# A change to a kernel

A Trainium2 kernel in raw Bass. Each change is traced through the code before it is run; then its result is given, and at the end why.

## The inputs

From the reference program:

~~~python
kernel_name = 'mk_gnn_resnorm_d2_gnn_r8_81a827'
~~~

The reference program's inputs, by name, type and shape:

~~~text
x: float32 [6250, 128]
src: int32 [100000]
dst: int32 [100000]
edge_attr_128: float32 [100000, 128]
edge_type_100: int32 [100000]
L0_gnn_fc_w: float32 [512, 128]
L0_gnn_attn: float32 [100, 4, 128]
L1_gnn_W: float32 [128, 128]
L1_gnn_b: float32 [128]
L1_gnn_a1_w: float32 [128]
L1_gnn_a1_b: float32 [1]
L1_gnn_a2_w: float32 [128]
L1_gnn_a2_b: float32 [1]
~~~

## The kernel

This version passes the check below. Parts that the changes do not touch are left out, as marked.

~~~python
from contextlib import ExitStack
import concourse.bass as bass
from concourse import mybir
ALU = mybir.AluOpType
ACT = mybir.ActivationFunctionType
AX = mybir.AxisListType
F32 = mybir.dt.float32
BF16 = mybir.dt.bfloat16
I32 = mybir.dt.int32
U16 = mybir.dt.uint16
F16 = mybir.dt.float16
F32R = mybir.dt.float32r
P = 128
N = 6250
E = 100000
NP = P * -(-N // P)
BN = 122
BMUL, BSHIFT = 2149, 18
NS = -(-N // BN)
NX = NS * BN
NLAST = N - (NS - 1) * BN
PMAIN = 112
CHUNKS = [(q, min(q + 8, NS)) for q in range(0, NS, 8)]
RUNS = [(0, 32), (32, 44), (44, NS)]
EARLY = RUNS[1][1]
TAIL = 48
BY_DVE = [q for q in range(NS) if (q % 4 == 3 if q < RUNS[0][1] else q % 2 == 1)]
BY_ACT = [q for q in range(NS) if q not in BY_DVE]
HC = 4
HCHUNKS = NS // HC
TG = 4
X_DVE = 3
GE = TG * P
G0 = 4 * -(-E // (4 * GE))
EP = G0 * GE
T0 = G0 * TG
HALF = T0 // 2
G1 = 8 * -(-(G0 + NS) // 8)
G1_LEAST = 8 * -(-G0 // 8)
T1 = G1 * TG
W = 64
NREL, NH = 100, 4
D4 = NH * P
SLOTS = 4
S1 = 8
LAG = 5
AHEAD = 5
I1_FIRST = G1_LEAST - 2 * 8 + AHEAD
D1 = 4
HROW = P + 2
HX = P + 3
OROW = P + 1
BIG = 1.0e30
SLOPE0, SLOPE1, EPS = 0.2, 0.01, 1e-5
J = 32
PARTS3 = 3
RSLOTS = 4
RLAG = 3
CH = -(-T1 // P)
NEAR_W = 5
NEAR_FIRST = 11
NEAR_PER = 4
NEAR_BACK = 0
NEAR_N = CH * P // (NEAR_PER * TG)
TS = CH * P * P
TRASH = 2 * TS
MAX_PASSES = max(-(-NP // W), GE // J)
PASS_IN = 16 * TG * G0 // SLOTS
PASS_SC = 16 * G0 // SLOTS
PAIR_BITS = 10
OH_ACT = list(range(5, NS, 6))
LOW_BITS = 12
def build(nc, x, x_t, e, src_pg, dst_pg, dst_g, rel_g, fcT, attn, WT, Wn, b, a1, a1b, a2, a2b, out):
    with ExitStack() as ctx:
        def sb(name, shape, dt=F32):
            return ctx.enter_context(nc.sbuf_tensor(name, shape, dt))
        def sem(name):
            return ctx.enter_context(nc.semaphore(name))
        def sems(name, n):
            return [sem(f"{name}{i}") for i in range(n)]
        base_dram = nc.dram_tensor("base_dram", (2, G0), I32).ap()
        table = nc.dram_tensor("sorted_edges", (TRASH + NS * J, 1), F32).ap()
        h_dram = nc.dram_tensor("h_rows", (NX + 1, HROW), F32).ap()
        h_blocks = h_dram[0:NX, :].rearrange("(b p) k -> p b k", p=BN)
        near_dram = nc.dram_tensor("near_records", (NEAR_N, P), I32).ap()
        near_row = near_dram.rearrange("m r -> (m r)")
        far_dram = nc.dram_tensor("far_rows", ((NEAR_N + 1) * P, HROW), F32).ap()
        loc_dram = nc.dram_tensor("sorted_sources", (TS // GE, GE), BF16).ap()
        iota_i = sb("iota_i", [P, 2 * P], I32)
        iota_row = sb("iota_row", [P, P])
        iota_ci = sb("iota_ci", [P, 1], I32)
        iota_col = sb("iota_col", [P, 1])
        neg_col = sb("neg_col", [P, 1])
        ident = sb("ident", [P, P])
        ident_b = sb("ident_b", [P, P], BF16)
        tri = sb("tri", [P, P])
        tri_b = sb("tri_b", [P, P], BF16)
        tri_high = sb("tri_high", [P, P], BF16)
        pair_col = sb("pair_col", [P, NS // 2], BF16)
        odd_b = sb("odd_b", [P, T0], BF16)
        neg_row = sb("neg_row", [P, NS])
        sel = sb("sel", [P, 2 * NS - 1], BF16)
        ones = sb("ones", [P, P])
        neg_big = sb("neg_big", [P, 1])
        eps_col = sb("eps_col", [P, 1])
        fc_sb = sb("fc_sb", [P, D4])
        at_p = sb("at_p", [NREL, 2, D4], F32R)
        w_out = sb("w_out", [P, P])
        wt_sb = sb("wt_sb", [P, HX])
# ... lines 110 to 162 left out
        msg = room[:, e_end:].rearrange("p (s u k) -> p s u k", s=2, u=TG)
        rel_sb = sb("rel_sb", [NREL, 2, GE], I32)
        rel_abs = sb("rel_abs", [NREL, GE])
        rel_oh = sb("rel_oh", [NREL, 2, GE], F32R)
        boh = sb("boh", [P, 2, TG, NS])
        joh = sb("joh", [P, 2, TG, J])
# ... lines 169 to 210 left out
        near_raw, near_dst = [w_flat[:, 2 * GE + j * P:2 * GE + (j + 1) * P].bitcast(I32) for j in (NEAR_W, NEAR_W + 1)]
        near_off, far_off = [rel_abs[:, j * NEAR_PER * NEAR_N:(j + 1) * NEAR_PER * NEAR_N].bitcast(I32) for j in range(2)]
        near_off_v, far_off_v = [f.rearrange("p (m c) -> p m c", c=NEAR_PER)[:, :, NEAR_PER - 1] for f in (near_off, far_off)]
        near_at = S1 * GE // 2 + SLOTS * GE
        near_bf, near_lo, near_in, near_b, far_idx = [
            accT[:, near_at + j * NEAR_N:near_at + (j + 1) * NEAR_N] for j in range(5)]
        spare = e_end + HROW
        near_pw, far_n = room[:, spare:spare + NEAR_W], room[:, spare + NEAR_W:spare + NEAR_W + 1]
        trips, far_col = [room[:, spare + NEAR_W + j:spare + NEAR_W + j + 1].bitcast(I32) for j in (1, 2)]
        near_b, far_idx = near_b.bitcast(I32), far_idx.bitcast(I32)
        neg_near = accT[:, near_at + 5 * NEAR_N:near_at + 13 * NEAR_N].rearrange("p (m w) -> p m w", w=8)
        near_gap = boh[:, :, :, :].rearrange("p s u k -> p (s u k)").bitcast(BF16)[:, 0:NEAR_W * P].rearrange(
            "p (w r) -> p w r", w=NEAR_W)
        loc_b = hs[:, :, :].rearrange("p a k -> p (a k)")[:, GE:GE + CH * P // 2].bitcast(BF16)
        loc_row = z[:, 1, :, :].rearrange("p a k -> p (a k)").bitcast(BF16).rearrange("p (s k) -> p s k", s=RSLOTS)
        at_f, at_r = z_flat[0:NREL, 0:D4], z_flat[0:NREL, D4:2 * D4]
        pos = [y_flat[:, 0:T0], z_flat[:, 0:T0]]
        hs_flat = hs[:, :, :].rearrange("p a k -> p (a k)")
# ... lines 229 to 234 left out
        both = z_flat[:, 0:CH * P].bitcast(I32)
        near_sd = sd.rearrange("p (m r) -> p m r", r=NEAR_PER * TG)[:, :, NEAR_PER * TG - 1]
        near_both = both.rearrange("p (m r) -> p m r", r=NEAR_PER * TG)[:, :, NEAR_PER * TG - 1]
        msg_flat = msg[:, :, :, :].rearrange("p s u k -> p (s u k)")
# ... lines 239 to 242 left out
        before = accT[0:NS, 2 * GE:2 * GE + T0]
# ... lines 244 to 254 left out
        FP = [ctx.enter_context(nc.psum_tensor(f"FP{i}", [P, 2, 512], F32)) for i in range(2)]
        WP = [ctx.enter_context(nc.psum_tensor(f"WP{i}", [P, 512], F32)) for i in range(2)]
        def turned(q):
            return FP[q // HC % 2][0:BN, 0, q % HC * P:(q % HC + 1) * P]
        def h_raw(q):
            bank = (FP[q // HC % 2][0:BN, 1, :], WP[q // HC % 2][0:BN, :])[q % HC // 2]
            return bank[:, q % 2 * HX:(q % 2 + 1) * HX]
        EPS_T = ctx.enter_context(nc.psum_tensor("EP", [P, 512], F32))
        AP_ = ctx.enter_context(nc.psum_tensor("AP", [P, 512], F32))
        def rows_of(k):
            return FP[k % 2][:, 0, :]
        def back_of(k):
            return (EPS_T[:, 0:2 * TG * PARTS3], FP[0][:, 1, 0:2 * TG * PARTS3])[k % 2]
        near_p = WP[1][:, 0:HROW]
        def is_near(g):
            return g % NEAR_PER == NEAR_PER - 1 and g >= NEAR_FIRST
        def near_count(g):
            return g - (NEAR_FIRST - NEAR_PER)
        def sums_of(k):
            return (AP_[:, 0:OROW], FP[1][:, 1, 0:OROW])[k % 2]
# ... lines 275 to 329 left out
        sp_turn = sem("sp_turn")
# ... lines 331 to 353 left out
        near_out, near_loaded, far_loaded = e_in[0], e_in[1], e_in[2]
# ... lines 355 to 408 left out
        NLOADS = 12
        def pass_count(eng):
            eng.wait_ge(s_passes, 1)
            return eng.value_load(passes[0:1, 0:1], min_val=1, max_val=MAX_PASSES)
        def group_count(eng):
            eng.wait_ge(s_count, 1)
            return eng.value_load(more_groups[0:1, 0:1], min_val=0, max_val=G1 - G1_LEAST)
        def landed(g, k):
            return 16 * TG + (g - k) * (6 if is_near(k + 2 * S1) else 8)
        def trip_count(eng):
            eng.wait_ge(s_trips, 1)
            return eng.value_load(trips[0:1, 0:1], min_val=1, max_val=NEAR_N)
        def meet(eng, p):
            eng.sem_inc(pass_end, 1)
            eng.wait_ge(pass_go, p + 1)
            eng.sem_inc(meet_turn, 1)
        block = ctx.enter_context(nc.Block())
        @block.sync
        def _(sp):
# ... lines 428 to 454 left out
            def group(g, k, lead):
                if not lead:
                    sp.wait_ge(f_done, 2 * (g - SLOTS + 1))
                sp.dma_start(e_sb[:, k % SLOTS, :, :],
                             e[bass.ds(g * P, P), :].rearrange("p (u k) -> p u k", u=TG)).then_inc(e_in[k % SLOTS], 16)
                if k >= 2 or not lead:
                    sp.wait_ge(rel_absd, g - 1)
                sp.dma_start(rel_sb[:, k % 2, :],
                             rel_g[bass.ds(g, 1), :].to_broadcast([NREL, GE])).then_inc(rel_in[k % 2], 16)
            with sp.Fori(0, pass_count(sp)) as p:
                for k in range(SLOTS):
# ... lines 466 to 468 left out
                for k in range(SLOTS):
                    sp.wait_ge(sc_in[k], PASS_SC * (p + 1))
                    sp.sem_inc(sp_turn, 1)
                sp.wait_ge(pass_end, 4)
                for signal in (*pass_sems, pass_end):
                    sp.sem_clear(signal)
                sp.sem_inc(pass_go, 1)
            for side_of in range(2):
                sp.dma_start(tab[:, side_of, :].rearrange("p (c r) -> p c r", r=P),
                             table[side_of * TS:(side_of + 1) * TS, :].rearrange("(c p r) k -> p c (r k)", p=P, r=P)
                             ).then_inc(s_srt, 16)
            def sources(g, k, lead):
                if not lead:
                    sp.wait_ge(mT_ready, g - RSLOTS + 1)
                sp.dma_start(loc_row[:, k % RSLOTS, :],
                             loc_dram[bass.ds(g, 1), :].to_broadcast([P, GE])).then_inc(loc_in[k % RSLOTS], 16)
            for c in range(HCHUNKS):
                sp.wait_ge(n_hb, HC * (c + 1))
                sp.dma_start(h_blocks[0:PMAIN, HC * c:HC * (c + 1), :],
                             h_sb[0:PMAIN, HC * c:HC * (c + 1), 0:HROW]).then_inc(h_out, 16)
                if c == HCHUNKS // 2:
                    sp.wait_ge(s_loc, 1)
                    sp.dma_start(loc_dram.rearrange("g (u r) -> (g u) r", r=P).rearrange("(c p) r -> p c r", p=P),
                                 loc_b.rearrange("p (c r) -> p c r", r=P)).then_inc(loc_out, 16)
                    sp.dma_start(near_dram.rearrange("(c a) r -> a c r", c=CH),
                                 loc_i[NEAR_PER * TG - 1:P:NEAR_PER * TG, :].rearrange("p (c r) -> p c r", r=P)).then_inc(near_out, 16)
            sp.wait_ge(loc_out, 16)
            sp.wait_ge(near_out, 16)
            for k in range(RSLOTS):
                sources(k, k, True)
            n_trips = trip_count(sp)
            sp.sem_inc(far_put, 16)
            with sp.Fori(0, n_trips) as j:
                sp.wait_ge(far_landed, j * 16 + 16)
                sp.dma_start(far_dram[bass.ds(j * P + P, P), :], far_got).then_inc(far_put, 16)
                sp.wait_ge(far_put, j * 16 + 32)
                sp.sem_inc(sp_turn, 1)
            def near_records(g):
                if not isinstance(g, int) or g > NEAR_FIRST:
                    sp.wait_ge(near_shifted, g - NEAR_FIRST)
                sp.dma_start(near_raw[0:BN, :],
                             near_row[bass.ds((g - (NEAR_PER - 1)) * (P // NEAR_PER), P)].rearrange("(o r) -> o r", o=1)
                             .to_broadcast([BN, P])).then_inc(near_loaded, 16)
            def far_row(g):
                r = sp.value_load(far_off[0:1, bass.ds(g, 1)], min_val=0, max_val=NEAR_N * P)
                if not isinstance(g, int) or g > NEAR_FIRST:
                    sp.wait_ge(near_added, g - NEAR_FIRST)
                sp.dma_start(far_rows, far_dram[bass.ds(r, P), :]).then_inc(far_loaded, 16)
            def near_loads(g, k, base):
                if is_near(base + k + 2):
                    near_records(g + 2)
                if is_near(base + k - NEAR_BACK):
                    far_row(g - NEAR_BACK)
            more = group_count(sp)
            for g in range(RSLOTS, G1_LEAST - S1):
                sources(g, g % S1, False)
                near_loads(g, g % S1, g - g % S1)
            with sp.Fori(G1_LEAST - S1, sp.snap(more + (G1_LEAST - S1 + 1)), S1) as i:
                for k in range(S1):
                    sources(i + k, k, False)
                    near_loads(i + k, k, G1_LEAST - S1)
            sp.wait_ge(h_out, 16 * HCHUNKS)
            sp.wait_ge(h_small, 16 * HCHUNKS)
            for q0, q1 in CHUNKS:
                full = min(q1, NS - 1)
                sp.wait_ge(fin_act, sum(q < q1 for q in BY_ACT))
                sp.wait_ge(fin_dve, sum(q < q1 for q in BY_DVE))
                sp.dma_start(out[q0 * BN:full * BN, :].rearrange("(b p) k -> p b k", p=BN)[0:PMAIN, :, :],
                             xn[0:PMAIN, q0:full, :]).then_inc(s_out, 16)
            sp.dma_start(out[(NS - 1) * BN:N, :], xn[0:NLAST, NS - 1, :]).then_inc(s_out, 16)
            sp.wait_ge(s_out, 16 * (len(CHUNKS) + 1))
        @block.gpsimd
        def _(pool):
            pool.iota(iota_i[:, :], pattern=[[1, 2 * P]], base=0, channel_multiplier=0).then_inc(s_iota, 1)
            pool.iota(iota_ci[:, :], pattern=[[0, 1]], base=0, channel_multiplier=1).then_inc(s_iota, 1)
            pool.memset(zero, 0.0).then_inc(s_clear, 1)
            pool.memset(one_row[:, :], 1.0).then_inc(s_clear, 1)
            pool.memset(off[:, :], 0.0).then_inc(s_clear, 1)
            pool.memset(pos[0], 0.0).then_inc(s_clear, 1)
            pool.memset(s1t[:, :], 0.0).then_inc(s_clear, 1)
            pool.wait_ge(s_const, 2)
            pool.memset(pos[1], 0.0).then_inc(s_clear, 1)
            pool.wait_ge(s_filled, 48)
            def group(g, k, lead):
                if not lead:
                    pool.wait_ge(agg_done, g - SLOTS + 1)
                    pool.sem_inc(pool_turn, 1)
                for u in range(TG):
                    pool.indirect_dma_start(xg[:, k, u, 0:P], None, x[:, :], bass.IndirectOffsetOnAxis(
                        ap=pk[:, g, u:u + 1], axis=0)).then_inc(xg_in[k], 16)
            def scatter(g, k, lead):
                pool.wait_ge(r_copied, g + 1)
                if k:
                    pool.wait_ge(sc_in[k - 1], PASS_SC * p + 16 + (g - k) * 4)
                elif not lead:
                    pool.wait_ge(sc_in[SLOTS - 1], PASS_SC * p + g * 4)
                pool.sem_inc(pool_turn, 1)
                pool.indirect_dma_start(table[:, :], bass.IndirectOffsetOnAxis(ap=spot_i[:, g:g + 1], axis=0),
                                        runs[:, k, :], None).then_inc(sc_in[k], 16)
            with pool.Fori(0, pass_count(pool)) as p:
                for k in range(SLOTS):
                    group(k, k, True)
                    if k >= RLAG:
                        scatter(k - RLAG, k - RLAG, True)
                for g in range(SLOTS, G0):
                    group(g, g % SLOTS, False)
                    scatter(g - RLAG, (g - RLAG) % SLOTS, False)
# ... lines 576 to 588 left out
            def group1(g, k, lead):
                if not lead:
                    pool.wait_ge(step_done, g - S1 + 5)
                    pool.sem_inc(pool_turn, 1)
                for u in range(TG - is_near(g)):
                    pool.indirect_dma_start(hg[k][:, u, :], None, h_dram[:, :], bass.IndirectOffsetOnAxis(
                        ap=sd[:, g * TG + u:g * TG + u + 1], axis=0)).then_inc(g_in[k], 16)
            def late_group1(g, k):
                pool.wait_ge(i1_ready, g - (I1_FIRST - 1))
                pool.wait_ge(step_done, g - S1 + 5)
                pool.sem_inc(pool_turn, 1)
                for u in range(TG - is_near(k + 2 * S1)):
                    pool.indirect_dma_start(hg[k][:, u, :], None, h_dram[:, :], bass.IndirectOffsetOnAxis(
                        ap=idx1[:, k, u:u + 1], axis=0)).then_inc(g_in[k], 16)
            more = group_count(pool)
            for k in range(S1):
                group1(k, k, True)
                if k == 1:
                    n_trips = trip_count(pool)
                    with pool.Fori(0, n_trips) as j:
                        pool.wait_ge(far_picked, j + 1)
                        pool.sem_inc(pool_turn, 1)
                        pool.indirect_dma_start(far_got, None, h_dram[:, :], bass.IndirectOffsetOnAxis(
                            ap=far_col[:, 0:1], axis=0)).then_inc(far_landed, 16)
            for g in range(S1, I1_FIRST):
                group1(g, g % S1, False)
            for g in range(I1_FIRST, G1_LEAST - S1):
                late_group1(g, g % S1)
            with pool.Fori(G1_LEAST - S1, pool.snap(more + (G1_LEAST - S1 + 1)), S1) as i:
                for k in range(S1):
                    late_group1(i + k, k)
# ... lines 620 to 627 left out
        def _(act):
# ... lines 629 to 652 left out
            def relation(g, k, lead):
                act.wait_ge(rel_in[k % 2], 16 + (g - k % 2) * 8)
                if not (lead and k == 0):
                    act.wait_ge(rel_ready, g)
                nc.scalar.activation(rel_abs[:, :], rel_sb[:, k % 2, :], ACT.Abs,
                                     bias=neg_col[0:NREL, :]).then_inc(rel_absd, 1)
                act.wait_ge(rel_absd, g + 1)
                if k >= 2 or not lead:
                    act.wait_ge(w_done, TG * (g - 1))
                nc.scalar.activation(rel_oh[:, k % 2, :], rel_abs[:, :], ACT.Relu, bias=1.0,
                                     scale=-1.0).then_inc(rel_ready, 1)
            def copy(g, k, lead, u):
                act.wait_ge(w_done, TG * g + u + 1)
                if u % 2 == 0 and not (lead and 2 * k + u // 2 < 2):
                    act.wait_ge(z_done, 2 * g + u // 2 - 1)
                nc.scalar.activation(w_sb[:, u // 2, u % 2, :], WP[u % 2][:, :], ACT.Copy).then_inc(w_copied, 1)
            def blocks(g, k, lead):
                if k >= 2 or not lead:
                    act.wait_ge(r_done, g - 1)
                for u in range(TG):
                    ins = nc.scalar.activation(boh[:, k % 2, u, :],
                                               onehot[:, :, bass.ds(g * TG + u, 1)].rearrange("p b o -> p (b o)"),
                                               ACT.Identity, bias=0.0, scale=pay[:, bass.ds(g * TG + u, 1)])
                ins.then_inc(boh_ready, 1)
            def window_gap(g, k, lead):
                if not (lead and k == 0):
                    act.wait_ge(doh_ready, g)
                for u in range(TG):
                    ins = nc.scalar.activation(win_gap[:, u, :], iota_row[:, 0:W], ACT.Abs,
                                               bias=dloc[:, g * TG + u:g * TG + u + 1], scale=-1.0)
                ins.then_inc(gap_made, 1)
            def window(g, k, lead):
                act.wait_ge(gap_made, g + 1)
                if k >= 2 or not lead:
                    act.wait_ge(agg_done, g - 1)
                nc.scalar.activation(doh[:, k % 2, :, :], win_gap[:, :, :], ACT.Relu, bias=1.0,
                                     scale=-1.0).then_inc(doh_ready, 1)
            def compact(g, k, lead):
                act.wait_ge(r_done, g + 1)
                if not lead:
                    act.wait_ge(sc_in[k], PASS_SC * p + 16 + (g - k - SLOTS) * 4)
                nc.scalar.activation(runs[:, k, :], EPS_T[0:NS, 0:J], ACT.Copy).then_inc(r_copied, 1)
            def step(g, k, lead, left=SLOTS):
                blocks(g, k, lead)
                copy(g, k, lead, 0)
                window_gap(g, k, lead)
                copy(g, k, lead, 1)
                if left > 1:
                    relation(g + 1, (k + 1) % SLOTS, lead and k < SLOTS - 1)
                copy(g, k, lead, 2)
                window(g, k, lead)
                copy(g, k, lead, 3)
                compact(g, k, lead)
# ... lines 706 to 733 left out
            def idx(g, k):
                act.wait_ge(g_in[k], landed(g - S1, k))
                nc.scalar.activation(idx1[:, k, :], sd[:, bass.ds(g * TG, TG)], ACT.Copy).then_inc(i1_ready, 1)
            def block_s1(g, k, lead):
                if not lead:
                    act.wait_ge(step_done, g - S1 + 2)
                nc.scalar.activation(mparts[:, k, 0, :], s1_parts[:, bass.ds(g, 1), :].rearrange("p o c -> p (o c)"),
                                     ACT.Copy).then_inc(s1_ready, 1)
            def penalty(g, k, lead):
                act.wait_ge(mT_ready, g + 1)
                if k >= SLOTS or not lead:
                    act.wait_ge(v_done, g - 3)
                nc.scalar.activation(pen[:, k % SLOTS, :], mT[:, k % SLOTS, :], ACT.Identity, bias=neg_big[:, :],
                                     scale=BIG).then_inc(pen_ready, 1)
            def decays(g, k, lead):
                act.wait_ge(m_ready, g + 1)
                if k >= SLOTS or not lead:
                    act.wait_ge(st_ready, g - 3)
                nc.scalar.activation(decay[:, k % SLOTS:k % SLOTS + 1], dm[:, k % SLOTS:k % SLOTS + 1], ACT.Exp).then_inc(decay_ready, 1)
            def probs(g, k, lead):
                act.wait_ge(ed_ready, g + 1)
                if k >= 2 or not lead:
                    act.wait_ge(h_scaled, TG * (g - 1))
                nc.scalar.activation(pr[:, k % 2, :], ed[:, k % 2, :], ACT.Exp).then_inc(pr_ready, 1)
            def scale(g, k, lead):
                act.wait_ge(pr_ready, g + 1)
                for u in range(TG):
                    nc.scalar.activation(hg[k][:, u, 0:P + 1], hg[k][:, u, 0:P + 1], ACT.Identity, bias=0.0,
                                         scale=pr[:, k % 2, u:u + 1]).then_inc(h_scaled, 1)
            def near_onehot(g, k):
                act.wait_ge(near_shifted, near_count(g))
                for w in range(NEAR_W):
                    ins = nc.scalar.activation(near_gap[0:BN, w, :], near_dst[0:BN, :], ACT.Abs,
                                               bias=neg_near[0:BN, :, :].rearrange("p m w -> p (m w)")[:, bass.ds((g - (NEAR_PER - 1)) * (8 // NEAR_PER) + w, 1)])
                ins.then_inc(near_gapped, NEAR_PER)
                act.wait_ge(near_gapped, near_count(g))
                if not isinstance(g, int) or g > NEAR_FIRST:
                    act.wait_ge(near_done, g - NEAR_FIRST)
                nc.scalar.activation(near_oh[0:BN, :, :], near_gap[0:BN, :, :], ACT.Relu, bias=1.0,
                                     scale=-1.0).then_inc(near_hot, NEAR_PER)
            def step1(g, k, lead, ahead=True, near=True):
                if near and is_near(k + 5 + (0 if lead else 2 * S1)):
                    near_onehot(g + 5, k)
                if ahead:
                    penalty(g + 2, (k + 2) % S1, lead and k < S1 - 2)
                if not (lead and k < 2):
                    probs(g - 2, (k - 2) % S1, lead)
                    scale(g - 2, (k - 2) % S1, lead)
                if not (lead and k == 0):
                    decays(g - 1, (k - 1) % S1, lead)
# ... lines 784 to 805 left out
            def deviations(c):
                q0, q1 = RUNS[c]
                act.wait_ge(n_var, c + 1)
                nc.scalar.activation(rstd[:, q0:q1], mv[:, q0:q1, 1], ACT.Sqrt,
                                     bias=eps_col[0:BN, :]).then_inc(n_std, 1)
            def normal(q):
                nc.scalar.activation(xn[:, q, :], xn[:, q, :], ACT.Identity, bias=nmr[:, q:q + 1],
                                     scale=rstd[:, q:q + 1]).then_inc(fin_act, 1)
# ... lines 814 to 841 left out
        def _(pe):
# ... lines 843 to 894 left out
            def aggregate(g, k, lead):
                pe.wait_ge(x_added, g + 1)
                pe.wait_ge(doh_ready, g + 1)
                if not (lead and k == 0):
                    pe.wait_ge(acc_done, g)
                for u in range(TG):
                    pe.matmul(AP_[:, 0:W], msg[:, k % 2, u, :], doh[:, k % 2, u, :], start=(u == 0), stop=False)
                for u in range(X_DVE, TG):
                    mm = pe.matmul(AP_[:, 0:W], xg[:, k, u, 0:P], doh[:, k % 2, u, :], start=False,
                                   stop=(u == TG - 1))
                mm.then_inc(agg_done, 1)
            def compact(g, k, lead):
                pe.wait_ge(joh_ready, g + 1)
                pe.wait_ge(boh_ready, g + 1)
                if not (lead and k == 0):
                    pe.wait_ge(r_copied, g)
                for u in range(TG):
                    mm = pe.matmul(EPS_T[0:NS, 0:J], boh[:, k % 2, u, :], joh[:, k % 2, u, :],
                                   start=(u == 0), stop=(u == TG - 1))
                mm.then_inc(r_done, 1)
            def group(g, k, lead):
                products(g, k, lead, 0)
                products(g, k, lead, 1)
                if not (lead and k < 2):
                    aggregate(g - 2, (k - 2) % SLOTS, lead)
                products(g, k, lead, 2)
                products(g, k, lead, 3)
                compact(g, k, lead)
# ... lines 923 to 960 left out
            pe.wait_ge(near_base, 2)
            pe.matmul(WP[1][:, NEAR_N:NEAR_N + 1], ones[:, :], far_n[:, :], start=True, stop=True).then_inc(near_rep, 1)
            pe.wait_ge(s_trips, 1)
            def rows(g, k, lead):
                pe.wait_ge(g_in[k], landed(g, k))
                if not lead and is_near(k + 2 * S1):
                    pe.wait_ge(near_added, near_count(g))
                if k >= 2 or not lead:
                    pe.wait_ge(v_done, g - 1)
                for u in range(TG):
                    mm = pe.matmul(rows_of(k)[:, u * P:(u + 1) * P], hg[k][:, u, P + 1:P + 2].to_broadcast([P, P]),
                                   ident[:, :], start=True, stop=True)
                return mm
            def back(g, k, lead):
                pe.wait_ge(m_ready, g + 1)
                pe.wait_ge(s1_ready, g + 1)
                if k >= 2 or not lead:
                    pe.wait_ge(sm_read, g - 1)
                for u in range(TG):
                    mm = pe.matmul(back_of(k)[:, u * 2 * PARTS3:(u + 1) * 2 * PARTS3], mT[:, k % SLOTS, u * P:(u + 1) * P],
                                   mparts[:, k, :, :].rearrange("p c a -> p (c a)"), start=True, stop=True)
                return mm
            def attend(g, k, lead):
                pe.wait_ge(spots_ready, g + 1)
                pe.wait_ge(h_scaled, TG * (g + 1))
                if k >= 2 or not lead:
                    pe.wait_ge(st_ready, g - 1)
                for u in range(TG):
                    mm = pe.matmul(sums_of(k), spots[k % 4][:, u, :], hg[k][:, u, 0:P + 1],
                                   start=(u == 0), stop=(u == TG - 1))
                return mm
            def near_gather(g):
                r = pe.value_load(near_off[0:1, bass.ds(g, 1)], min_val=0, max_val=(NS - NEAR_W) * HX)
                pe.wait_ge(near_hot, near_count(g))
                if not isinstance(g, int) or g > NEAR_FIRST:
                    pe.wait_ge(near_added, g - NEAR_FIRST)
                for w in range(NEAR_W):
                    mm = pe.matmul(near_p, near_oh[0:BN, w, :], arena[0:BN, bass.ds(r + w * HX, HROW)],
                                   start=(w == 0), stop=(w == NEAR_W - 1))
                mm.then_inc(near_done, NEAR_PER)
            def step1(g, k, lead, ahead=True, near=True):
                if ahead:
                    rows(g + 2, (k + 2) % S1, lead and k < S1 - 2)
                mm = back(g, k, lead)
                if not (lead and k < 3):
                    mm = attend(g - 3, (k - 3) % S1, lead)
                mm.then_inc(step_done, 1)
                if near and is_near(k + 4 + (0 if lead else 2 * S1)):
                    near_gather(g + 4)
# ... lines 1010 to 1025 left out
        def _(dve):
            v = nc.vector
            steps = [0]
            def link(ins):
                steps[0] += 1
                ins.then_inc(dve_step, 1)
                dve.wait_ge(dve_step, steps[0])
# ... lines 1033 to 1061 left out
            for q in [q for q in range(NS) if q not in OH_ACT]:
                v.tensor_scalar(onehot[:, q, :], bk_b[:, :], float(q), None, ALU.is_equal).then_inc(s_oh, 1)
                if q == NS // 2:
                    dve.wait_ge(s_win, 16)
# ... lines 1066 to 1110 left out
            link(v.tensor_tensor(passes[:, :], passes[:, :], run_passes[:, :], ALU.max))
            v.tensor_scalar(shift[:, :], passes[:, :], float(J), float(J), ALU.mult, ALU.subtract).then_inc(s_passes, 1)
            dve.wait_ge(s_passes, 1)
            link(v.scalar_tensor_tensor(first[:, :], first[:, :], shift[0:NS, 0:1], trash[:, :], ALU.add, ALU.subtract))
# ... lines 1115 to 1138 left out
            v.tensor_scalar(start_b[:, :], start_b[:, :], -2.0 * BIG, BIG, ALU.mult, ALU.add)
            v.tensor_scalar(blk_i[:, :], blk_f[:, :], float(OROW), None, ALU.mult).then_inc(s_blk, 1)
            link(v.tensor_scalar(live[:, :], blk_f[:, :], float(NS), None, ALU.is_lt))
            link(v.tensor_reduce(n_live[:, :], live[:, :], AX.X, ALU.add))
            link(v.tensor_scalar(more_groups[:, :], n_live[:, :], float(S1 - 1), None, ALU.add))
            link(v.tensor_scalar(more_groups[:, :], more_groups[:, :], S1.bit_length() - 1, S1.bit_length() - 1,
                                 ALU.arith_shift_right, ALU.logical_shift_left))
            v.tensor_scalar(more_groups[:, :], more_groups[:, :], G1_LEAST, None, ALU.subtract).then_inc(s_count, 1)
            def members_of(m):
                if m >= 4:
                    dve.wait_ge(s_picked, m - 3)
                v.tensor_scalar(in_pair[m // 2 % 2], pair_b, float(m), None, ALU.is_equal).then_inc(s_member, 1)
            members_of(0)
            for m in range(NS // 2):
# ... lines 1153 to 1173 left out
            def records(g, k, lead):
                if not (lead and k < 2):
                    dve.wait_ge(r_done, g - 1)
                v.tensor_tensor(joh[:, k % 2, :, :], iota_row[:, 0:J].rearrange("p (o w) -> p o w", o=1)
                                .to_broadcast([P, TG, J]),
                                rank[:, bass.ds(g * TG, TG)].rearrange("p (u o) -> p u o", o=1)
                                .to_broadcast([P, TG, J]), ALU.is_equal).then_inc(joh_ready, 1)
            def accumulate(g, k, lead):
                r = dve.value_load(base_rep[0:1, bass.ds(g, 1)], min_val=0, max_val=NP)
                dve.wait_ge(agg_done, g + 1)
                if not (lead and k == 0):
                    dve.wait_ge(acc_done, g)
                v.tensor_tensor(accT[:, bass.ds(r, W)], accT[:, bass.ds(r, W)], AP_[:, 0:W],
                                ALU.add).then_inc(acc_done, 1)
            def weigh_pair(g, k, lead, h):
                dve.wait_ge(f_done, 2 * g + h + 1)
                dve.wait_ge(w_copied, TG * g + 2 * h + 2)
                if not (lead and k == 0):
                    dve.wait_ge(y_done, g)
                v.tensor_tensor(z[:, h, :, :], FP[h][:, :, :], w_sb[:, h, :, :], ALU.mult).then_inc(z_done, 1)
            def slope(g, k, lead):
                dve.wait_ge(z_done, 2 * g + 2)
                if not (lead and k == 0):
                    dve.wait_ge(hs_done, g)
                v.scalar_tensor_tensor(y[:, :, :, :], z[:, :, :, :], SLOPE0, z[:, :, :, :], ALU.mult,
                                       ALU.max).then_inc(y_done, 1)
            def halve(g, k, lead):
                dve.wait_ge(y_done, g + 1)
                if not (lead and k == 0):
                    dve.wait_ge(msg_ready, g)
                v.tensor_tensor(hs[:, :, :], y_all[:, :, 0:D4 // 2], y_all[:, :, D4 // 2:D4],
                                ALU.add).then_inc(hs_done, 1)
            def finish(g, k, lead):
                dve.wait_ge(hs_done, g + 1)
                if not (lead and k < 2):
                    dve.wait_ge(agg_done, g - 1)
                v.tensor_tensor(msg[:, k % 2, :, :], hs[:, :, 0:P], hs[:, :, P:2 * P],
                                ALU.add).then_inc(msg_ready, 1)
            def add_x(g, k, lead):
                dve.wait_ge(msg_ready, g + 1)
                dve.wait_ge(xg_in[k], PASS_IN * p + 16 * TG + (g - k) * 16)
                dve.sem_inc(dve_turn, 1)
                v.tensor_tensor(msg[:, k % 2, 0:X_DVE, :], msg[:, k % 2, 0:X_DVE, :], xg[:, k, 0:X_DVE, 0:P],
                                ALU.add).then_inc(x_added, 1)
# ... lines 1218 to 1230 left out
            with dve.Fori(0, pass_count(dve)) as p:
# ... lines 1232 to 1239 left out
                dve.wait_ge(gap_made, G0)
                v.tensor_scalar(dloc[:, :], dloc[:, :], float(W), None, ALU.subtract).then_inc(win_step, 1)
                dve.wait_ge(joh_ready, G0)
                v.tensor_scalar(rank[:, :], rank[:, :], float(J), None, ALU.add).then_inc(win_step, 1)
                v.tensor_scalar(spot[:, :], spot[:, :], float(J), None, ALU.subtract).then_inc(win_step, 1)
                v.tensor_scalar(left[:, :], left[:, :], float(J), None, ALU.add).then_inc(win_step, 1)
                dve.wait_ge(win_step, 7 * p + 4)
                v.scalar_tensor_tensor(spot_m[:, :], left[:, :], 0.0, spot[:, :], ALU.is_gt,
# ... lines 1248 to 1252 left out
                for k in range(SLOTS):
                    dve.wait_ge(sc_in[k], PASS_SC * (p + 1))
                    dve.sem_inc(dve_turn, 1)
                v.tensor_scalar(spot_i[:, :], spot_m[:, :], trash[:, 0:1], None, ALU.add).then_inc(win_step, 1)
                dve.wait_ge(win_step, 7 * p + 7)
                meet(dve, p)
            def moments(first, end):
                for q in range(first, end):
                    ins = v.bn_stats(stats[:, q, :], xn[:, q, :])
                link(ins)
                for q in range(first, end):
                    ins = v.bn_aggr(mv[:, q, :], stats[:, q, :])
                ins.then_inc(n_var, 1)
            def rates(n, run):
                dve.wait_ge(n_std, n)
                link(v.reciprocal(rstd[:, run], rstd[:, run]))
                v.scalar_tensor_tensor(nmr[:, run], mv[:, run, 0], -1.0, rstd[:, run], ALU.mult,
                                       ALU.mult).then_inc(n_rs, 1)
# ... lines 1271 to 1305 left out
            dve.wait_ge(t_cast, 1)
            v.tensor_scalar(sd, both, 8, None, ALU.arith_shift_right).then_inc(s_dec, 1)
            link(v.tensor_scalar(ss, both, 255, P - 1, ALU.bitwise_and, ALU.bitwise_xor))
            dve.wait_ge(s_loc, 1)
            dve.wait_ge(near_out, 16)
            v.tensor_copy(ssf, ss).then_inc(s_ssf, 1)
            dve.wait_ge(n_s1t, 1)
            v.tensor_copy(s1t[:, 0:BN], EPS_T[0:NS, 0:BN]).then_inc(n_s1c, 1)
            dve.wait_ge(n_s1g, 1)
            v.tensor_copy(WP[0][:, 0:P], iota_row[:, :])
            v.tensor_copy(WP[0][:, P:P + 1], iota_col[:, :])
            v.memset(top[:, :], -BIG)
            link(v.tensor_copy(s1g[:, :], AP_[:, 0:G1]))
            link(v.tensor_copy(s1_parts[:, :, 0], s1g[:, :]))
            link(v.tensor_tensor(s1_rest, s1g[:, :], s1_parts[:, :, 0], ALU.subtract))
            link(v.tensor_copy(s1_parts[:, :, 1], s1_rest))
            link(v.tensor_tensor(s1_rest, s1_rest, s1_parts[:, :, 1], ALU.subtract))
            v.tensor_copy(s1_parts[:, :, 2], s1_rest).then_inc(l1_ready, 1)
            dve.wait_ge(l1_ready, 1)
            dve.wait_ge(s_dec, 1)
            link(v.tensor_scalar(near_b[:, :], near_sd, BMUL, None, ALU.mult))
            link(v.tensor_scalar(near_b[:, :], near_b[:, :], BSHIFT, None, ALU.arith_shift_right))
            link(v.tensor_scalar(near_b[:, :], near_b[:, :], NS - NEAR_W, None, ALU.min))
            v.tensor_copy(near_bf[:, :], near_b[:, :]).then_inc(near_base, 1)
            v.memset(near_off[:, :], 0)
            v.memset(far_off[:, :], 0)
            link(v.tensor_scalar(near_pw[:, :], iota_row[:, 0:NEAR_W], float(-BN), iota_col[:, 0:1], ALU.mult,
                                 ALU.subtract))
            v.tensor_scalar(near_off_v, near_b[0:NREL, :], HX, None, ALU.mult)
            dve.wait_ge(near_rep, 1)
            link(v.tensor_scalar(near_bf[:, :], WP[1][:, 0:NEAR_N], float(BN), None, ALU.mult))
            v.tensor_tensor(near_lo[:, :], near_sd, near_bf[:, :], ALU.subtract)
            link(v.tensor_tensor(neg_near[:, :, 0:NEAR_W],
                                 near_pw[:, :].rearrange("p (o w) -> p o w", o=1).to_broadcast([P, NEAR_N, NEAR_W]),
                                 near_bf[:, :].rearrange("p (m o) -> p m o", o=1).to_broadcast([P, NEAR_N, NEAR_W]),
                                 ALU.subtract))
            link(v.tensor_scalar(near_in[:, :], near_lo[:, :], float(NEAR_W * BN), None, ALU.is_lt))
            link(v.scalar_tensor_tensor(near_in[:, :], near_lo[:, :], 0.0, near_in[:, :], ALU.is_ge, ALU.mult))
            link(v.scalar_tensor_tensor(near_in[:, :], near_both, 0.0, near_in[:, :], ALU.is_gt, ALU.is_gt))
            link(v.tensor_reduce(far_n[:, :], near_in[:, :], AX.X, ALU.add))
            dve.sem_inc(near_base, 1)
            link(v.scalar_tensor_tensor(near_lo[:, :], near_sd, float(-NX), near_in[:, :], ALU.add, ALU.mult))
            v.tensor_scalar(far_idx[:, :], near_lo[:, :], float(NX), None, ALU.add)
            dve.wait_ge(near_rep, 2)
            link(v.tensor_scalar(far_n[:, :], WP[1][:, NEAR_N:NEAR_N + 1], 1.0, None, ALU.min))
            v.tensor_scalar(far_off_v, iota_row[0:NREL, 1:NEAR_N + 1], far_n[0:NREL, 0:1], float(P), ALU.mult, ALU.mult)
            link(v.tensor_scalar(trips[:, :], far_n[:, :], float(NEAR_N - 1), 1.0, ALU.mult, ALU.add))
            dve.sem_inc(s_trips, 1)
            def members(g, k, lead):
                dve.wait_ge(loc_in[k % RSLOTS], 16 + (g - k % RSLOTS) * (16 // RSLOTS))
                v.tensor_tensor(mT[:, k % SLOTS, :], loc_row[:, k % RSLOTS, :], WP[0][:, P:P + 1].to_broadcast([P, GE]),
                                ALU.is_equal).then_inc(mT_ready, 1)
            def update(g, k, lead):
                r = dve.value_load(blk_i[0:1, bass.ds(g, 1)], min_val=0, max_val=NS * OROW)
                dve.wait_ge(step_done, g + 5)
                dve.wait_ge(decay_ready, g + 1)
                if not (lead and k == 0):
                    dve.wait_ge(st_ready, g)
                v.scalar_tensor_tensor(o_all[:, bass.ds(r, OROW)], o_all[:, bass.ds(r, OROW)], decay[:, k % SLOTS:k % SLOTS + 1],
                                       sums_of(k), ALU.mult, ALU.add).then_inc(st_ready, 1)
            def edge_parts(g, k, lead):
                dve.wait_ge(step_done, g + 2)
                v.tensor_reduce(sm[:, :, :], back_of(k).rearrange("p (u c a) -> p u c a", c=2, a=PARTS3), AX.X,
                                ALU.add).then_inc(sm_read, 1)
            def edge_sum(g, k, lead, at):
                dve.wait_ge(sm_read, g + 1)
                v.tensor_tensor(el[:, 0, :], sm[:, :, 0],
                                hg_all[:, bass.ds(at, 1), :, P + 1].rearrange("p o u -> p (o u)"),
                                ALU.add).then_inc(edge_summed, 1)
            def edge_lrelu(g, k, lead):
                dve.wait_ge(edge_summed, g + 1)
                v.scalar_tensor_tensor(el[:, 1, :], el[:, 0, :], SLOPE1, el[:, 0, :], ALU.mult,
                                       ALU.max).then_inc(edge_sloped, 1)
            def edge_shift(g, k, lead):
                dve.wait_ge(edge_sloped, g + 1)
                if k >= 2 or not lead:
                    dve.wait_ge(pr_ready, g - 1)
                v.tensor_tensor(ed[:, k % 2, :], el[:, 1, :], sm[:, :, 1], ALU.subtract).then_inc(ed_ready, 1)
            def maximum(g, k, lead):
                dve.wait_ge(pen_ready, g + 1)
                dve.wait_ge(step_done, g if not lead or k else 1)
                dve.sem_inc(dve_turn, 1)
                v.tensor_tensor_reduce(junk[:, :], pen[:, k % SLOTS, :], rows_of(k), 1.0, -BIG, ALU.add, ALU.max,
                                       vmax[:, :]).then_inc(v_done, 1)
            def max_old(g, k, lead):
                if k >= 1 or not lead:
                    dve.wait_ge(m_ready, g)
                v.tensor_tensor(top_old[:, :], top[:, :], start_b[:, bass.ds(g, 1)].to_broadcast([P, 2]),
                                ALU.min).then_inc(old_ready, 1)
            def max_raw(g, k, lead):
                dve.wait_ge(v_done, g + 1)
                dve.wait_ge(old_ready, g + 1)
                v.scalar_tensor_tensor(top[:, 0:1], vmax[:, :], s1g[:, bass.ds(g, 1)], top_old[:, 0:1], ALU.add,
                                       ALU.max).then_inc(raw_ready, 1)
            def part(at, j):
                return mparts[:, bass.ds(at, 1), 1, j:j + 1].rearrange("p o a -> p (o a)")
            def max_lrelu(g, k, lead, at):
                dve.wait_ge(raw_ready, g + 1)
                v.scalar_tensor_tensor(top[:, 1:2], top[:, 0:1], SLOPE1, top[:, 0:1], ALU.mult, ALU.max)
                v.scalar_tensor_tensor(part(at, 0), top[:, 0:1], SLOPE1, top[:, 0:1], ALU.mult,
                                       ALU.max).then_inc(top_ready, 1)
            def max_rest(g, k, lead, at):
                dve.wait_ge(top_ready, g + 1)
                if k >= SLOTS or not lead:
                    dve.wait_ge(decay_ready, g - 3)
                v.tensor_tensor(rest[:, :], top[:, 1:2], part(at, 0), ALU.subtract)
                v.tensor_tensor(part(at, 1), top[:, 1:2], part(at, 0), ALU.subtract)
                v.tensor_tensor(dm[:, k % SLOTS:k % SLOTS + 1], top_old[:, 1:2], top[:, 1:2], ALU.subtract).then_inc(rest_ready, 1)
            def max_out(g, k, lead, at):
                dve.wait_ge(rest_ready, g + 1)
                v.tensor_tensor(part(at, 2), rest[:, :], part(at, 1), ALU.subtract).then_inc(m_ready, 1)
            dve.wait_ge(s_ssf, 1)
            def spread(g, k, lead):
                v.tensor_tensor(spots[k % 4], WP[0][:, 0:P].rearrange("p (o w) -> p o w", o=1).to_broadcast([P, TG, P]),
                                ssf[:, bass.ds(g * TG, TG)].rearrange("p (u o) -> p u o", o=1)
                                .to_broadcast([P, TG, P]), ALU.is_equal).then_inc(spots_ready, 1)
            def near_shift(g):
                dve.wait_ge(near_loaded, near_count(g) * (16 // NEAR_PER))
                if not isinstance(g, int) or g > NEAR_FIRST:
                    dve.wait_ge(near_gapped, g - NEAR_FIRST)
                v.tensor_scalar(near_dst[0:BN, :], near_raw[0:BN, :], 8, None,
                                ALU.arith_shift_right).then_inc(near_shifted, NEAR_PER)
            def near_add(g, at):
                dve.wait_ge(near_done, near_count(g))
                dve.wait_ge(far_loaded, near_count(g) * (16 // NEAR_PER))
                dve.wait_ge(step_done, g - 3)
                v.tensor_tensor(hg_all[:, bass.ds(at, 1), TG - 1, :].rearrange("p o k -> p (o k)"), near_p, far_rows,
                                ALU.add).then_inc(near_added, NEAR_PER)
            def step1(g, k, lead, at, edge_at, ahead=True, near=2, near_slot=None):
                prev = None if lead and k < 2 else (g - 2, (k - 2) % S1, lead)
# ... lines 1436 to 1461 left out
            def weights(q0, q1):
                link(v.tensor_scalar(rstd[:, q0:q1], o_sb[:, q0:q1, P], 1.0e-30, None, ALU.max))
                link(v.reciprocal(rstd[:, q0:q1], rstd[:, q0:q1]))
# ... lines 1465 to 1484 left out
            def normal(q):
                v.tensor_scalar(xn[:, q, :], xn[:, q, :], rstd[:, q:q + 1], nmr[:, q:q + 1], ALU.mult,
                                ALU.add).then_inc(fin_dve, 1)
            mine = [[q for q in BY_DVE if q0 <= q < q1] for q0, q1 in RUNS]
            more = group_count(dve)
            tail = dve.snap(more + (G1_LEAST - TAIL))
            members(0, 0, True)
            members(1, 1, True)
            for k in range(S1):
                step1(k, k, True, k, k - 2)
            for g in range(S1, G1_LEAST - TAIL - S1):
                step1(g, g % S1, False, g % S1, (g - 2) % S1)
            with dve.Fori(G1_LEAST - TAIL - S1, dve.snap(more + (G1_LEAST - TAIL - S1 + D1 + 1)), D1) as i:
                half = dve.snap(i & (S1 - D1))
                other = dve.snap(S1 - 2 - half)
                for k in range(D1):
                    step1(i + k, k, False, half + k, half + (k - 2) if k >= 2 else other + k, True, 2,
# ... lines 1502 to 1529 left out
            def average(q0, q1):
                weights(q0, q1)
                for q in range(q0, q1):
                    ins = v.scalar_tensor_tensor(xn[:, q, :], o_sb[:, q, 0:P], rstd[:, q:q + 1], xn[:, q, :],
                                                 ALU.mult, ALU.add)
                link(ins)
                moments(q0, q1)
            dve.wait_ge(st_ready, dve.snap(more + G1_LEAST))
            average(*RUNS[2])
            rates(3, slice(*RUNS[2]))
# ... lines 1540 to 1542 left out
def kernel(x, src, dst, edge_attr_128, edge_type_100, L0_gnn_fc_w, L0_gnn_attn, L1_gnn_W, L1_gnn_b, L1_gnn_a1_w,
# ... lines 1544 to 1572 left out
    args = [nc.dram_tensor(k, a.shape, mybir.dt.from_np(a.dtype), kind="ExternalInput").ap()
            for k, a in arrays.items()]
    args.append(nc.dram_tensor("out_x2", (N, P), F32, kind="ExternalOutput").ap())
# ... lines 1576 to 1579 left out
~~~

## The check

Each version is built for the chip and then run in the instruction-level simulator with its race detector on. The run must end, and the outputs must be finite and agree with the reference within bounds. A version can fail by a data race, a semaphore race, a deadlock, NaN or inf, wrong values, a read of memory that it has not written, or a refusal by the build. The simulator fills memory that was never written with NaN and refuses most reads of bytes that still belong to an earlier tile.

## Change 1, to the kernel above

~~~diff
--- before.py
+++ after.py
@@ -58,9 +58,9 @@
 RLAG = 3
 CH = -(-T1 // P)
 NEAR_W = 5
-NEAR_FIRST = 11
-NEAR_PER = 4
-NEAR_BACK = 0
+NEAR_FIRST = 9
+NEAR_PER = 2
+NEAR_BACK = 1
 NEAR_N = CH * P // (NEAR_PER * TG)
 TS = CH * P * P
 TRASH = 2 * TS
@@ -527,6 +527,9 @@
                 for k in range(S1):
                     sources(i + k, k, False)
                     near_loads(i + k, k, G1_LEAST - S1)
+            far_row(sp.snap(more + (G1_LEAST - 1)))
+            sp.wait_ge(near_loaded, sp.snap((more + near_count(G1_LEAST + 1)) * (16 // NEAR_PER)))
+            sp.sem_inc(sp_turn, 1)
             sp.wait_ge(h_out, 16 * HCHUNKS)
             sp.wait_ge(h_small, 16 * HCHUNKS)
             for q0, q1 in CHUNKS:
@@ -1348,7 +1351,7 @@
             v.tensor_scalar(far_idx[:, :], near_lo[:, :], float(NX), None, ALU.add)
             dve.wait_ge(near_rep, 2)
             link(v.tensor_scalar(far_n[:, :], WP[1][:, NEAR_N:NEAR_N + 1], 1.0, None, ALU.min))
-            v.tensor_scalar(far_off_v, iota_row[0:NREL, 1:NEAR_N + 1], far_n[0:NREL, 0:1], float(P), ALU.mult, ALU.mult)
+            v.tensor_scalar(far_off_v, iota_i[0:NREL, 1:NEAR_N + 1], far_n[0:NREL, 0:1], float(P), ALU.mult, ALU.mult)
             link(v.tensor_scalar(trips[:, :], far_n[:, :], float(NEAR_N - 1), 1.0, ALU.mult, ALU.add))
             dve.sem_inc(s_trips, 1)
             def members(g, k, lead):
~~~

### Trace

1. The hunks, in order.
- Constants: `NEAR_FIRST` 11→9, `NEAR_PER` 4→2, `NEAR_BACK` 0→1. `NEAR_N` goes from 64 to 128. This moves near/far views, DRAM records, far rows, trip count, near waits and the `hg` gathers skipped.
- SP, after its last loop: one more `far_row`, a wait on `near_loaded`, and an increment of `sp_turn`.
- DVE: `far_off_v` takes its numbers from `iota_i`, not `iota_row`.

2. Sizes. NS=52, G0=196, G1=248, G1_LEAST=200, CH=8. `near_off` and `far_off` take 2*128=256 columns each, ending at 512, the width of `rel_abs`. In `accT`, `near_at`=4096; five pieces end at 4736 and `neg_near` ends at 5760. The `accT` declaration is omitted, but `accumulate` starts a W-wide slice at up to NP=6272. `near_gap` needs 640 bf16 against 832. `WP[1]` uses columns 0..128. These fit; hidden aliases of `accT` cannot be excluded.

3. Does `iota_i` cover the new slice? `1:NEAR_N+1` is 1:129, beyond the 128 columns of `iota_row` but inside `iota_i`, `[P, 2 * P]`. Its writer is `pool.iota(iota_i...)`, base 0, the same in every partition. VectorE computes in fp32 and converts integer streams, by the Trainium skill's VectorE page; 128*128=16384 is exact. The output is a 128-element int32 view. The `far_n` scalar is separated from its producer by `link`. No printed line overwrites `iota_i`.

4. Do records match groups? The DRAM store takes partitions 7,15,...,127: 16 rows, equal to NEAR_N/CH. Tile 8m+7 is tile 3 of group 2m+1. `near_records(g)` reads from (g-1)*64=128m. `neg_near` is indexed by (g-1)*4=8m. `near_off_v` fills odd columns and is read by `g`. All agree.

5. Do gather counts agree? Lead groups 0..7 are not near, so each slot starts with 64. Group 9 in slot 1 issues three gathers: 64+48=112, and `landed(9,1)`=64+8*6=112. Slot 7's group 15 likewise reaches 112. Even slots keep 8 per group, or 64 per reuse. The late code's `is_near(k + 2 * S1)` selects the same odd slots.

6. Handshakes: `near_count(9)`=2 and `near_count(11)`=4, while compute increments are 2. Load waits use 8 times that: 16, 32. `near_records(11)` waits `near_shifted` 2; `far_row(11)` waits `near_added` 2. Each buffer is consumed before refill, so its DMA semaphore has one load outstanding.

7. Can the later far load deadlock? SP issues records 9 at step 7 and far 9 at step 10. `sources(10)` needs `mT_ready` 7, hence `members(6)`, while PE needs group 9 added before `rows(9)` in step 7. For group 11, SP first needs `near_added` 2 and `mT_ready` 9 at its step 12. At 101, records 103 need shift 101; far 101 follows at step 102 after add 99 and `members(98)`. Those prerequisites precede group 101's add. DVE's `step1` ordering is left out, so its exact placement cannot be checked.

8. Is the single near PSUM buffer safe at period two? PE at step g gathers g+4 and waits for add g+2. Its `rows(g+2)` already waits for that add. The add waits `near_done`, and the next gather waits `near_added`; PE write and DVE read are ordered both ways. `near_oh` is guarded by `near_done`, and `near_dst` by `near_gapped`.

9. The end. With `more`=0, loop k=0 issues far 191, then k=2,4,6 issue 193,195,197. Far 199 is missing inside; the new `far_row(more + 199)` supplies it after add 197. Far loads 9..199 number 96, total 1536, matching `near_count(199)*8`=192*8.

10. Loop k=7 also loads records 201, which no group uses. Its address 12800..12927 fits 16384; at `more`=48, 15872..15999 fits. It waits for shift 199, so `near_raw` is free of its last needed reader. Loads 9..201 number 97, total 1552, exactly the new wait (194)*8. Completion is collected before output stores. Another iteration makes 201 a real group and moves the extra load by eight. Later hidden use of that `w_flat` range is not visible.

11. Far storage has 129 blocks; offset 128*128 reaches the last one. `trips` is 1 or 128, within NEAR_N, and SP's `far_put`/`far_landed` counts are unaffected by the period.

12. No printed fault remains. The riskiest access is the final far row and surplus record; `far_row(sp.snap(more + (G1_LEAST - 1)))` and the exact `near_loaded` wait close them. Hidden DVE `step1` ordering leaves some deadlock risk. The forecast is a pass.

Verdict before the run: it passes the check (chance of passing: 73 in 100).

### Result

The version passed the check.

## Why change 1 passed

A near version failed with a semaphore race:

~~~text
SemaphoreRace: The program ends on core 0 but no engine of the core is ordered after these semaphore increments. Wait for each on core 0 before the program ends (a plain Pool drain also waits for Pool's own DMAs):
  semaphore $141 e_in1: SP (I-3108) (incremented it to 1616)
~~~

From that version to this one:

~~~diff
--- before.py
+++ after.py
@@ -529,4 +529,6 @@
                     near_loads(i + k, k, G1_LEAST - S1)
             far_row(sp.snap(more + (G1_LEAST - 1)))
+            sp.wait_ge(near_loaded, sp.snap((more + near_count(G1_LEAST + 1)) * (16 // NEAR_PER)))
+            sp.sem_inc(sp_turn, 1)
             sp.wait_ge(h_out, 16 * HCHUNKS)
             sp.wait_ge(h_small, 16 * HCHUNKS)
~~~

With period 2, SP runs one record load past the last group: at k=7 of its last trip, `is_near(base + k + 2)` tests 192+7+2=201, which is odd. No printed consumer is left to wait for that load, because the last near group is `more`+199. The kernel before the change had no such load: with period 4 the loop's record loads were 195 and 199, and both are consumed.

`sp.wait_ge(near_loaded, ...)` closes it. `near_count(201)` is 194, so the target is (`more`+194)*8. `near_loaded` is `e_in[1]`, and the near version's message names `e_in1` incremented to 1616. That value is 101 loads of 16, groups 9 to 209, which fits `more`=8: (8+194)*8=1616. The near version lacks only the wait and the `sp_turn` increment after it. The message states the rule: some engine must be ordered after each semaphore increment it names, here a DMA load's, before the program ends.

The far side also holds. The added `far_row(sp.snap(more + (G1_LEAST - 1)))` issues the last far row, which `NEAR_BACK = 1` pushes out of the loop, and `near_add` waits for it through `far_loaded`. What the dangling load would do on a chip is not run.

The trace in hindsight. The forecast was right. Steps 9 and 10 decided it: the missing far row 199, the surplus records 201, and a wait equal to the count of loads issued. Recounted, 97*16=1552=194*8 at `more`=0, and 101*16=1616=202*8 at `more`=8, the value in the message. Step 7 rested on the left-out DVE `step1`, step 2 on the undeclared size and aliases of `accT`, step 10 on later use of `w_flat`. The pass settles these doubts for this simulated input: no deadlock, no space or aliasing fault was met. Other values of `more` are not run.

To carry over. When a prefetch's period or lead changes, list the loads issued in the last trip against the groups that consume them; a load left without a consumer must still be known complete before the program ends, as here by a completion wait whose target equals the total increments (for Pool's own DMAs a plain Pool drain also serves).
